# A change to a kernel

A Trainium2 kernel in raw Bass. Each change is traced through the code before it is run; then its result is given, and at the end why.

## The inputs

From the reference program:

~~~python
kernel_name = 'mk_adj_ffn_d1_adj_r2_9f2adb'
~~~

The reference program's inputs, by name, type and shape:

~~~text
x: float32 [2048, 512]
adj: float32 [2048, 2048]
L0_gnn_W_seq: float32 [512, 512]
L0_gnn_a1: float32 [32]
L0_gnn_a2: float32 [32]
L0_gnn_W_out: float32 [512, 512]
L0_gnn_b_out: float32 [512]
L0_ffn_proj: float32 [512, 16]
L0_ffn_C1: float32 [16, 256]
L0_ffn_Win1: float32 [513, 256]
L0_ffn_Wout1: float32 [2048, 256]
L0_ffn_C2: float32 [16, 256]
L0_ffn_Win2: float32 [2049, 256]
L0_ffn_Wout2: float32 [512, 256]
~~~

## The kernel

This version passes the check below. Parts that the changes do not touch are left out, as marked.

~~~python
from contextlib import ExitStack
import concourse.bass as bass
from concourse import mybir
F32 = mybir.dt.float32
F32R = mybir.dt.float32r
BF16 = mybir.dt.bfloat16
F8 = mybir.dt.float8e4
I8 = mybir.dt.int8
I32 = mybir.dt.int32
ALU = mybir.AluOpType
ACT = mybir.ActivationFunctionType
AX = mybir.AxisListType
P = 128
def gat_ffn(nc, x, adj_t, w_seq, a1, a2, w_out, b_out, proj, c1, win1, wout1_t, c2, win2, wout2_t, out):
    N, D = x.shape
    DH = a1.shape[0]
    H = D // DH
    T = N // P
    KD = D // P
    E, R = c1.shape
    KR = R // P
    O = win2.shape[0] - 1
    KO = O // P
    C = 4
    CT = N // C
    EPS = 1e-5
    EDGE = 8.0
    DV = DH + 1
# ... lines 29 to 34 left out
    BANKS = 8
# ... lines 36 to 45 left out
    with ExitStack() as ctx:
        def sem(name):
            return ctx.enter_context(nc.semaphore(name))
        psum = [ctx.enter_context(nc.psum_tensor(f"bank{b}", [P, 512], F32)) for b in range(BANKS)]
# ... lines 50 to 52 left out
        def place(name, shape, dt=F32, over=None):
            size = size_of[dt]
            for n in shape[1:]:
                size *= n
            size = -(-size // 32) * 32
            offset = at[0] if over is None else over
            if over is None:
                at[0] += size
            assert offset + size <= SBUF_END, (name, offset + size - SBUF_END)
            return nc.alloc_sbuf_tensor_at(name, shape, dt, offset=offset)
        ident = place("ident", [P, P])
        ROWS_AT = at[0]
        rows = place("rows", [P, T, D])
        x_rows = rows
        hidden = rows
# ... lines 68 to 83 left out
        sums = place("sums", [P, T, 2, DV])
        scaled = place("scaled", [P, T, 2, DH])
# ... lines 86 to 88 left out
        scale_n = place("scale_n", [P, T, 2])
        at[0] = SETUP_AT
        w_seq_sb = place("w_seq_sb", [P, KD, D])
        a12 = place("a12", [P, 2, DH])
        wa = place("wa", [P, KD, 2 * H])
        wa_prod = place("wa_prod", [P, 2, KD, D])
        adj_stage = place("adj_stage", [P, 2, N])
        xn = [place(f"xn{i}", [P, D]) for i in range(2)]
        xn_t = [place(f"xn_t{i}", [P, KD, P]) for i in range(2)]
        s1_t = place("s1_t", [H, N])
        stats = place("stats", [P, T, 6])
        mean_var = place("mean_var", [P, T, 2])
        std = place("std", [P, T])
        rstd = place("rstd", [P, T])
        smax = place("smax", [P, H])
        shifted = place("shifted", [P, 3, T, H])
        HALF = KR * CT
        z1_pre = place("z1_pre", [P, C, 2, HALF], F32, ROWS_AT)[:, :, 0, :].rearrange("p c (k n) -> p c k n", k=KR)
        z1_lo = place("z1_lo", [P, C, 2, HALF], F32R, ROWS_AT)[:, :, 0, :].rearrange("p c (k n) -> p c k n", k=KR)
        z1_hi = place("z1_hi", [P, C, 2, HALF], F32R, ROWS_AT)[:, :, 1, :].rearrange("p c (k n) -> p c k n", k=KR)
        xn2_lo = place("xn2_lo", [P, C, 2, HALF], F32R, ROWS_AT)[:, 0:KD // KR, 1, :]\
            .rearrange("p c (k n) -> p c k n", k=KR)
        TH = T // 2
        ENT = 4 * TH * E
        ent_names = ("z", "sq", "rest", "sorted", "sorted2", "cum", "cum2", "mean",
                     "msq", "root", "tau", "pick", "a")
        ent = {n: place(f"ent_{n}", [P, TH, E], F32, ROWS_AT + 8 * HALF * (2 + i // 8) + 4 * HALF + ENT * (i % 8))
               for i, n in enumerate(ent_names)}
        at[0] = SEQ_AT
        STAGE_AT = at[0]
        PIECE = 2 * D
        stage = [place(f"stage{i}", [P, PIECE]) for i in range(2)]
        W_OUT_AT = at[0]
        w_out_hi = place("w_out_hi", [P, KD, D], F32R)
        w_out_lo = place("w_out_lo", [P, KD, D], F32R)
        b_hi = place("b_hi", [1, D], F32R)
        b_lo = place("b_lo", [1, D], F32R)
        ones = place("ones", [1, P], F32R)
# ... lines 127 to 133 stand in the diff
        c_raw = place("c_raw", [3 * E, 2, R])
        assert at[0] <= EDGES_AT
        at[0] = EDGES_AT
        x2 = place("x2", [P, T, D])
        win1_hi = place("win1_hi", [P, KD, R], F32R)
        win1_lo = place("win1_lo", [P, KD, R], F32R)
        wout1_hi = place("wout1_hi", [P, KR, O], F32R)
        wout1_lo = place("wout1_lo", [P, KR, O], F32R)
        win2_hi = place("win2_hi", [P, KO, R], F32R)
        win2_lo = place("win2_lo", [P, KO, R], F32R)
        a_all = place("a_all", [P, T, 3 * E], F32R)
        u_sb = place("u_sb", [P, T, E])
        c_hl = place("c_hl", [3 * E, 2, R], F32R)
        k_int = place("k_int", [P, E], I32)
        k_row = place("k_row", [P, E])
        inv_k = place("inv_k", [P, E])
        col = {n: place(f"col_{n}", [P, TH]) for n in ("sum", "mean", "var", "std", "rstd", "max", "support", "tau")}
        stats2 = place("stats2", [P, T, 6])
        mean_var2 = place("mean_var2", [P, T, 2])
        std2 = place("std2", [P, T])
        rstd2 = place("rstd2", [P, T])
        WORK_AT = at[0]
        hq = [place(f"hq{i}", [P, D]) for i in range(2)]
        h_hi = [place(f"h_hi{i}", [P, KD, P], F32R) for i in range(2)]
        h_lo = [place(f"h_lo{i}", [P, KD, P], F32R) for i in range(2)]
        y_exp = place("y_exp", [P, 2, D])
        x_plus = place("x_plus", [P, 2, D])
        xn2 = [place(f"xn2_{i}", [P, D]) for i in range(2)]
        xn2_hi = place("xn2_hi", [P, KD, CT], F32R)
        HR = 4
        a_col = place("a_col", [P, T // C, 3 * E], F32, W_OUT_AT + 8 * KD * D + 4 * CT)
        gate2 = place("gate2", [P, KR, CT], F32, STAGE_AT)
        out_rows = place("out_rows", [P, 2, D], F32, STAGE_AT + 4 * KR * CT)
        at[0] = WORK_AT
        z_tmp = place("z_tmp", [P, KR, CT])
        z2_hi = place("z2_hi", [P, KR, CT], F32R)
        z2_lo = place("z2_lo", [P, KR, CT], F32R)
        h_full = [place(f"h_full{i}", [P, CT]) for i in range(2)]
        hr_hi = [place(f"hr_hi{i}", [P, CT], F32R) for i in range(HR)]
        hr_lo = [place(f"hr_lo{i}", [P, CT], F32R) for i in range(HR)]
        a_t = place("a_t", [3 * E, CT], F32R, W_OUT_AT + 8 * KD * D)
# ... lines 175 to 196 left out
        def stage_of(n):
            hi = pieces[n][1]
# ... lines 199 to 233 left out
        scale_ready = sem("scale_ready")
        scaled_ready = sem("scaled_ready")
        head_done = sem("head_done")
# ... lines 237 to 240 left out
        small_ready = sem("small_ready")
        hq_in = [sem(f"hq_in{i}") for i in range(2)]
        h_turned = sem("h_turned")
# ... lines 244 to 255 left out
        xn2_ready = sem("xn2_ready")
        xn2_turned = sem("xn2_turned")
        xn2_hi_ready = sem("xn2_hi_ready")
        xn2_lo_ready = sem("xn2_lo_ready")
        u_done = sem("u_done")
        u_ready = sem("u_ready")
        z1_pre_done = sem("z1_pre_done")
# ... lines 263 to 277 left out
        z1_hi_ready = sem("z1_hi_ready")
        z1_ready = sem("z1_ready")
# ... lines 280 to 295 left out
        def _(sp):
            for i in range(2):
                sp.sem_inc(out_saved[i], 16)
# ... lines 299 to 305 left out
            with sp.Fori(1, T // 2) as tp:
                for i in range(2):
                    sp.wait_ge(edges_ready, 2 * tp + i - 1)
                    sp.sem_inc(sp_passed_waits)
# ... lines 310 to 321 left out
            with sp.Fori(1, H // 2) as hp:
                for i in range(2):
                    sp.wait_ge(neg_cut, SIGNS + T * (2 * hp + i - 1))
                    sp.sem_inc(sp_passed_waits)
# ... lines 326 to 333 left out
            sp.wait_ge(vals_ready, H)
            for n in range(W_OUT_PIECES):
                load_piece(n)
            sp.dma_start(proj_sb[:], proj.rearrange("(k p) n -> p k n", p=P)).then_inc(small_in, 16)
# ... lines 338 to 340 left out
            sp.wait_ge(neg_cut, SIGNS + T * H)
            sp.wait_ge(pos_dve, N_PDVE * H)
            sp.wait_ge(pos_pool, N_POOL * H)
            for q in range(2):
                sp.dma_start(x2[:, q * TQ:(q + 1) * TQ, :], x_view[:, q * TQ:(q + 1) * TQ, :]).then_inc(x2_in[q], 16)
            sp.wait_ge(head_done, ONE + H)
            def load_hidden(tp):
                for i in range(2):
                    if tp > 0:
                        sp.wait_ge(h_turned, 2 * tp + i - 1)
                    sp.dma_start(hq[i][:], hidden[:, 2 * tp + i, :]).then_inc(hq_in[i], 16)
            load_hidden(0)
            for s in range(3):
                sp.dma_start(c_raw[s * E:(s + 1) * E, 0, :], c1).then_inc(small_in, 16)
                sp.dma_start(c_raw[s * E:(s + 1) * E, 1, :], c2).then_inc(small_in, 16)
            load_piece(W_OUT_PIECES)
            for tp in range(1, T // 2):
                load_hidden(tp)
                load_piece(W_OUT_PIECES + tp)
                if tp in (1, 2):
                    q = 1 + tp
                    sp.dma_start(x2[:, q * TQ:(q + 1) * TQ, :], x_view[:, q * TQ:(q + 1) * TQ, :]).then_inc(x2_in[q], 16)
            for n in range(W_OUT_PIECES + T // 2, len(pieces)):
                load_piece(n)
            with sp.Fori(0, T // 2) as tp:
                for i in range(2):
                    sp.wait_ge(o_ready, ONE + 2 * tp + i + 1)
                    sp.sem_inc(sp_passed_waits)
# ... lines 369 to 372 left out
        TPC = T // C
# ... lines 374 to 380 left out
        def _(pool):
            pool.sem_inc(head_done, ONE)
            nc.gpsimd.memset(ident[:], 1.0).then_inc(ident_ready, 1)
# ... lines 384 to 387 left out
            nc.gpsimd.partition_all_reduce(guard[:], smax[:], P, bass.bass_isa.ReduceOp.max).then_inc(guard_ready, 1)
            def cut_pos(h, j):
# ... lines 390 to 395 left out
                nc.gpsimd.tensor_tensor(m[:, 1, :].bitcast(I32), edges[:, j, :].bitcast(I32), m[:, 0, :].bitcast(I32),
                                        ALU.subtract).then_inc(pos_pool, 1)
            def combine(h):
                pool.wait_ge(scale_ready, h + 1)
                nc.gpsimd.tensor_tensor(scaled[:], sums[:, :, :, 0:DH], scale_n[:].unsqueeze(3).to_broadcast([P, T, 2, DH]),
                                        ALU.mult).then_inc(scaled_ready, 1)
                pool.wait_ge(scaled_ready, h + 1)
                nc.gpsimd.tensor_tensor(hidden[:, :, bass.ds(DH * h, DH)], scaled[:, :, 0, :], scaled[:, :, 1, :],
                                        ALU.add).then_inc(head_done, 1)
            def lo_piece(n):
                pool.wait_ge(w_hi_ready, n + 1)
                nc.gpsimd.tensor_tensor(pieces[n][2], stage_of(n), pieces[n][1].bitcast(F32), ALU.subtract)\
                    .then_inc(w_lo_ready, 1)
            def head(h, is_last):
                for j in range(GROUP, T):
                    cut_pos(h, j)
# ... lines 412 to 421 stand in the diff
            with pool.Fori(0, H - 1) as h:
                head(h, False)
            head(H - 1, True)
            nc.gpsimd.iota(k_int[:], pattern=[[1, E]], base=1, channel_multiplier=0).then_inc(k_ready, 1)
            for n in range(W_OUT_PIECES, len(pieces)):
                lo_piece(n)
            for c in range(C):
                pool.wait_ge(a_ready, (c * TPC) // TH + 1)
                if c > 0:
                    pool.wait_ge(a_turned, c)
                nc.gpsimd.tensor_copy(a_col[:], a_all[:, c * TPC:(c + 1) * TPC, :].bitcast(F32)).then_inc(a_col_ready, 1)
        @block.scalar
        def _(act):
            act.sem_inc(seq_ready, ONE)
            act.sem_inc(gate2_ready, ONE)
            act.sem_inc(h_full_ready, ONE)
            act.wait_ge(dve_step, T + 1 + T)
            nc.scalar.activation(std[:], mean_var[:, :, 1], ACT.Sqrt).then_inc(std_ready, 1)
            def copy_xn_t(t, i):
                act.wait_ge(xn_turned, t + 1)
                act.wait_ge(proj_done, t + 1)
                nc.scalar.activation(xn_t[i][:].rearrange("p k n -> p (k n)"), psum[i][:, :], ACT.Copy).then_inc(xn_t_ready, 1)
            def adj_tile(tp, i):
                act.wait_ge(adj_in[i], 16 * tp + 16)
                nc.scalar.activation(edges[:, bass.ds(2 * tp + i, 1), :].rearrange("p a n -> p (a n)"), adj_stage[:, i, :],
                                     ACT.Copy, scale=EDGE).then_inc(edges_ready, 1)
# ... lines 448 to 467 left out
            def sign(h, i, j):
# ... lines 469 to 471 left out
                nc.scalar.activation(signs[:, j % SIGNS, :], s1_bc[i][:], ACT.Sign,
                                     bias=s12[:, j, bass.ds(H + h, 1)]).then_inc(signs_act, 1)
# ... lines 474 to 488 left out
            wait_s1(H // 2 - 1, 1)
            def hi_piece(n):
                act.wait_ge(piece_in[n % 2], 16 * (n // 2 + 1))
                nc.scalar.activation(pieces[n][1], stage_of(n), ACT.Copy).then_inc(w_hi_ready, 1)
            for j in range(T):
                sign(H - 1, 1, j)
                if j >= T - W_OUT_PIECES:
                    hi_piece(j - (T - W_OUT_PIECES))
            def copy_h_hi(t, i):
                act.wait_ge(h_turned, t + 1)
                act.wait_ge(y_done, t + 1)
                nc.scalar.activation(flat_kn(h_hi[i][:]), psum[i][:, :], ACT.Copy).then_inc(h_hi_ready, 1)
            def exp_y(t, i):
                act.wait_ge(y_done, 2 + t + 1)
                act.wait_ge(x2_ready, t + 1)
# ... lines 504 to 531 stand in the diff
                    act.wait_ge(z1_pre_done, KR * q + k + 1)
                    nc.scalar.activation(z1_pre[:, q, k, :], psum[6][:, :], ACT.Copy).then_inc(z1_pre_ready, 1)
            def ent_root(half, which):
                if which == 0:
                    act.wait_ge(var_ready, half + 1)
                    nc.scalar.activation(col["std"][:], col["var"][:], ACT.Sqrt).then_inc(var_std_ready, 1)
                else:
                    act.wait_ge(delta_ready, half + 1)
                    nc.scalar.activation(ent["root"][:], ent["msq"][:], ACT.Sqrt).then_inc(root_ready, 1)
            act.sem_inc(y_low_ready, 2)
# ... lines 542 to 557 stand in the diff
                n += 1
            def copy_a_t(c):
                act.wait_ge(a_turned, c + 1)
                nc.scalar.activation(a_t[:], psum[0][0:3 * E, :], ACT.Copy).then_inc(a_t_ready, 1)
            def chunk(c, first, is_last):
                for o in range(KO):
# ... lines 564 to 566 left out
                    nc.scalar.activation(h_full[o % 2][:], psum[1 + o % 3][:, :], ACT.Gelu).then_inc(h_full_ready, 1)
                    if o in GATE2_AT:
# ... lines 569 to 572 left out
                        nc.scalar.activation(gate2[:, k, :], psum[0][:, :], ACT.Copy).then_inc(gate2_ready, 1)
# ... lines 574 to 583 left out
        def _(dve):
            dve.sem_inc(s12_ready, ONE)
            steps = [0]
            def step(instruction):
                steps[0] += 1
                instruction.then_inc(dve_step, 1)
                dve.wait_ge(dve_step, steps[0])
            for q in range(4):
                dve.wait_ge(x_in[q], 16)
                with dve.Fori(q * TQ, (q + 1) * TQ) as t:
                    nc.vector.bn_stats(stats[:, bass.ds(t, 1), :].rearrange("p a s -> p (a s)"),
                                       x_rows[:, bass.ds(t, 1), :].rearrange("p a s -> p (a s)")).then_inc(dve_step, 1)
# ... lines 596 to 610 left out
            for s in range(2):
                nc.vector.tensor_reduce(wa[:, :, s * H:(s + 1) * H], wa_prod[:, s].rearrange("p k (h d) -> p k h d", d=DH),
                                        AX.X, ALU.add).then_inc(wa_ready, 1)
            def norm(t, i):
                nc.vector.tensor_scalar(xn[i][:], x_rows[:, bass.ds(t, 1), :].rearrange("p a s -> p (a s)"),
                                        mean_var[:, bass.ds(t, 1), 0:1].rearrange("p a s -> p (a s)"),
                                        rstd[:, bass.ds(t, 1)], ALU.subtract, ALU.mult).then_inc(xn_ready, 1)
            def evict_scores(t, i):
# ... lines 619 to 621 left out
                nc.vector.tensor_copy(s1_t[:, bass.ds(P * t, P)], psum[6 + i][0:H, 0:P]).then_inc(s12_ready, 1)
# ... lines 623 to 634 left out
            nc.vector.tensor_scalar(neg_s2[:], s2_all, -1.0, None, ALU.mult).then_inc(shifted_ready, 1)
            dve.wait_ge(guard_ready, 1)
            guard_bc = guard[:].unsqueeze(1).to_broadcast([P, T, H])
            nc.vector.tensor_tensor(shifted[:, 0], s2_all, guard_bc, ALU.subtract).then_inc(shifted_ready, 1)
# ... lines 639 to 642 left out
            SPLIT, SCALE = 5, 3
            def split_values(h, i, base):
# ... lines 645 to 649 left out
                nc.vector.tensor_tensor(
                    weighted[:, :, :, 0:DH], seq[:, :, bass.ds(DH * h, DH)].unsqueeze(2).to_broadcast([P, T, 2, DH]),
                    wt.unsqueeze(3).to_broadcast([P, T, 2, DH]), ALU.mult).then_inc(dve_step, 1)
                nc.vector.tensor_copy(weighted[:, :, :, DH], wt).then_inc(dve_step, 1)
# ... lines 654 to 656 left out
                nc.vector.tensor_tensor(r, w, v[:, :, 0, :], ALU.subtract).then_inc(dve_step, 1)
# ... lines 658 to 660 left out
                nc.vector.tensor_tensor(v[:, :, 2, :], r, v[:, :, 1, :], ALU.subtract).then_inc(vals_ready, 1)
# ... lines 662 to 678 left out
            def empty_banks(h, base):
                dve.wait_ge(head_done, ONE + h)
                for b in range(BANKS):
                    dve.wait_ge(bank_passed, BANKS * (2 + NG * h + NG - 1) + b + 1)
                    nc.vector.tensor_reduce(
                        sums[:, b * Q_PER_BANK:(b + 1) * Q_PER_BANK].rearrange("p q s d -> p (q s) d"),
                        psum[b][:, 0:2 * Q_PER_BANK * SIDE].rearrange("p (g a d) -> p g d a", a=PART, d=DV),
                        AX.X, ALU.add).then_inc(bank_free, 1)
                dve.wait_ge(bank_free, BANKS * (h + 2))
                rs = row_scale[:, :, bass.ds(h, 1), :].rearrange("p t a s -> p t (a s)")
                nc.vector.tensor_tensor(den2[:], sums[:, :, :, DH], rs, ALU.mult).then_inc(dve_step, 1)
                dve.wait_ge(dve_step, base + 1)
                nc.vector.tensor_reduce(den[:], den2[:], AX.X, ALU.add).then_inc(dve_step, 1)
# ... lines 692 to 694 left out
                nc.vector.tensor_tensor(scale_n[:], rs, rden[:].unsqueeze(2).to_broadcast([P, T, 2]), ALU.mult)\
                    .then_inc(scale_ready, 1)
            def wait_s1(hp, i):
                dve.wait_ge(s1_in[i], 16 * hp + 16)
            dve.sem_inc(neg_cut, SIGNS)
            dve.sem_inc(bank_free, BANKS)
# ... lines 701 to 707 left out
            def head(h, hp_next, i, is_last):
# ... lines 709 to 714 left out
                if not is_last:
# ... lines 716 to 718 left out
                empty_banks(h, SETUP_STEPS + SPLIT + (SPLIT + SCALE) * h + (0 if is_last else SPLIT))
            def split_next(h, i):
                dve.wait_ge(bank_passed, BANKS * (NG * h + 2))
                split_values(h + 1, 1 - i, SETUP_STEPS + SPLIT + (SPLIT + SCALE) * h)
            with dve.Fori(0, H // 2 - 1) as hp:
                for i in range(2):
# ... lines 725 to 740 stand in the diff
                dve.wait_ge(h_hi_ready, t + 1)
                nc.vector.tensor_tensor(flat_kn(h_lo[i][:]), psum[i][:, :], flat_kn(h_hi[i][:]).bitcast(F32), ALU.subtract)\
                    .then_inc(h_lo_ready, 1)
            def add_x(t, i):
                row = x2[:, bass.ds(t, 1), :].rearrange("p a s -> p (a s)")
                dve.wait_ge(y_low_ready, 2 + t + 1)
                dve.wait_ge(x2_ready, t + 1)
                nc.vector.scalar_tensor_tensor(out=x_plus[:, i, :], in0=psum[2 + i][:, :], scalar=0.0, in1=row,
                                               op0=ALU.max, op1=ALU.add).then_inc(x_plus_ready, 1)
                dve.wait_ge(y_exp_ready, t + 1)
                dve.wait_ge(x_plus_ready, 2 + t + 1)
                nc.vector.scalar_tensor_tensor(out=row, in0=y_exp[:, i, :], scalar=-1.0, in1=x_plus[:, i, :],
# ... lines 753 to 794 stand in the diff
            def step(instruction):
                ent_steps[0] += 1
                instruction.then_inc(ent_step, 1)
                dve.wait_ge(ent_step, ent_steps[0])
            def over_e(a):
                return a.unsqueeze(2).to_broadcast([P, TH, E])
            def over_t(a):
                return a.unsqueeze(1).to_broadcast([P, TH, E])
            def ent_constants():
                dve.wait_ge(k_ready, 1)
                step(nc.vector.tensor_copy(k_row[:], k_int[:]))
                step(nc.vector.memset(keep[:], 1.0))
                step(nc.vector.reciprocal(inv_k[:], k_row[:]))
                step(nc.vector.memset(keep[:, :, 0:1], 0.0))
            def ent_norm(half):
                dve.wait_ge(u_ready, TH // TPC * (half + 1))
                u = u_sb[:, half * TH:(half + 1) * TH, :]
                step(nc.vector.tensor_reduce(col["sum"][:], u, AX.X, ALU.add))
                step(nc.vector.tensor_scalar(col["mean"][:], col["sum"][:], 1.0 / E, None, ALU.mult))
                step(nc.vector.tensor_tensor(e["z"], u, over_e(col["mean"][:]), ALU.subtract))
                step(nc.vector.tensor_tensor(e["sq"], e["z"], e["z"], ALU.mult))
                step(nc.vector.tensor_reduce(col["sum"][:], e["sq"], AX.X, ALU.add))
                nc.vector.tensor_scalar(col["var"][:], col["sum"][:], 1.0 / E, EPS, ALU.mult, ALU.add).then_inc(var_ready, 1)
            def ent_sort(half):
# ... lines 819 to 833 left out
                step(nc.vector.tensor_tensor(e["sorted2"], e["sorted"], e["sorted"], ALU.mult))
                kf = keep[:].rearrange("p t e -> p (t e)")
                step(nc.vector.tensor_tensor_scan(flat["cum"], kf, flat["sorted"], 0.0, ALU.mult, ALU.add))
                step(nc.vector.tensor_tensor_scan(flat["cum2"], kf, flat["sorted2"], 0.0, ALU.mult, ALU.add))
                step(nc.vector.tensor_tensor(e["mean"], e["cum"], over_t(inv_k[:]), ALU.mult))
                step(nc.vector.tensor_tensor(e["msq"], e["cum2"], over_t(inv_k[:]), ALU.mult))
                step(nc.vector.tensor_tensor(e["cum"], e["mean"], e["mean"], ALU.mult))
                step(nc.vector.tensor_tensor(e["msq"], e["msq"], e["cum"], ALU.subtract))
                step(nc.vector.tensor_tensor(e["msq"], over_t(inv_k[:]), e["msq"], ALU.subtract))
                nc.vector.tensor_scalar(e["msq"], e["msq"], 0.0, None, ALU.max).then_inc(delta_ready, 1)
            def ent_values(half):
                dve.wait_ge(root_ready, half + 1)
                step(nc.vector.tensor_tensor(e["tau"], e["mean"], e["root"], ALU.subtract))
                step(nc.vector.tensor_tensor(e["sq"], e["tau"], e["sorted"], ALU.is_le))
                step(nc.vector.tensor_reduce(col["support"][:], e["sq"], AX.X, ALU.add))
                step(nc.vector.tensor_tensor(e["pick"], over_t(k_row[:]), over_e(col["support"][:]), ALU.is_equal))
                step(nc.vector.tensor_tensor(e["pick"], e["pick"], e["tau"], ALU.mult))
                step(nc.vector.tensor_reduce(col["tau"][:], e["pick"], AX.X, ALU.add))
                step(nc.vector.tensor_tensor(e["z"], e["z"], over_e(col["tau"][:]), ALU.subtract))
                step(nc.vector.tensor_scalar(e["z"], e["z"], 0.0, None, ALU.max))
                step(nc.vector.tensor_tensor(e["a"], e["z"], e["z"], ALU.mult))
                a = a_all[:, half * TH:(half + 1) * TH, :]
                step(nc.vector.tensor_copy(a[:, :, 0:E], e["a"]))
                step(nc.vector.tensor_copy(a[:, :, 2 * E:3 * E], e["a"]))
                nc.vector.tensor_tensor(a[:, :, E:2 * E], e["a"], a[:, :, 0:E].bitcast(F32), ALU.subtract).then_inc(a_ready, 1)
# ... lines 859 to 874 stand in the diff
                                               scalar=bias1[:, k:k + 1], in1=psum[0][:, :],
                                               op0=ALU.add, op1=ALU.mult).then_inc(z1_tmp_ready, 1)
            def split_z1(c):
                hi, lo = (z[:, bass.ds(c, 1), :, :].rearrange("p a k n -> p (a k) n") for z in (z1_hi, z1_lo))
                dve.wait_ge(z1_tmp_ready, KR * (c + 1))
                nc.vector.tensor_copy(hi, z_tmp[:]).then_inc(z1_hi_ready, 1)
                dve.wait_ge(z1_hi_ready, c + 1)
                nc.vector.tensor_tensor(lo, z_tmp[:], hi.bitcast(F32), ALU.subtract).then_inc(z1_ready, 1)
            def start_z2(c):
                dve.wait_ge(gate2_ready, ONE + KR * (c + 1))
                dve.wait_ge(h_used, HR + KO * (c + 1))
                for k in range(KR):
                    nc.vector.scalar_tensor_tensor(out=z_tmp[:, k, :], in0=psum[4 + k][:, :], scalar=bias2[:, k:k + 1],
                                                   in1=gate2[:, k, :], op0=ALU.add, op1=ALU.mult).then_inc(z2_tmp_ready, 1)
            def split_z2(c):
                dve.wait_ge(z2_tmp_ready, ONE + KR * (c + 1))
                dve.wait_ge(o_done, ONE + TPC * c)
                nc.vector.tensor_copy(z2_hi[:], z_tmp[:]).then_inc(z2_hi_ready, 1)
                dve.wait_ge(z2_hi_ready, c + 1)
                nc.vector.tensor_tensor(z2_lo[:], z_tmp[:], z2_hi[:].bitcast(F32), ALU.subtract).then_inc(z2_ready, 1)
            def rows_out(c, t):
                n = TPC * c + t
                dve.wait_ge(o_done, ONE + n + 1)
                dve.wait_ge(out_saved[t % 2], 16 + 16 * ((TPC // 2) * c + t // 2))
                nc.vector.tensor_tensor(out_rows[:, t % 2, :], psum[6 + t % 2][:, :],
                                        x2[:, bass.ds(n, 1), :].rearrange("p a s -> p (a s)"), ALU.add).then_inc(o_ready, 1)
# ... lines 901 to 908 left out
            def chunk(c, first, is_last):
                if not first:
                    dve.wait_ge(z1_ready, c + 1)
                    start_z2(c - 1)
                for o in range(KO):
# ... lines 914 to 920 left out
                    if o in GATE1_AT and not is_last:
                        k = GATE1_AT[o]
                        if k == 0:
                            dve.wait_ge(z1_ready, c + 1)
# ... lines 925 to 929 left out
            dve.sem_inc(h_split, 2)
            dve.sem_inc(z2_tmp_ready, ONE)
            dve.sem_inc(o_ready, ONE)
            dve.wait_ge(z1_pre_ready, KR * C)
# ... lines 934 to 945 left out
        def _(pe):
            mm = nc.tensor.matmul
# ... lines 948 to 961 left out
            pe.sem_inc(proj_done, 2)
# ... lines 963 to 978 left out
            def group(h, i, g):
# ... lines 980 to 987 left out
                for b in range(BANKS):
                    if g == 0:
                        pe.wait_ge(bank_free, BANKS * h + b + 1)
                    if g == 0 or b == 0:
                        pe.sem_inc(pe_passed_waits)
# ... lines 993 to 1001 left out
            pe.sem_inc(bank_passed, 2 * BANKS)
# ... lines 1003 to 1007 left out
            HI_LO = ((0, 0), (1, 0), (0, 1))
            def turn_h(t, i, saved):
                pe.wait_ge(hq_in[i], saved)
                pe.wait_ge(h_lo_ready, t + 1)
                for k in range(KD):
                    m = nc.tensor.transpose(psum[i][:, k * P:(k + 1) * P], hq[i][:, k * P:(k + 1) * P], ident[:])
                m.then_inc(h_turned, 1)
            def out_project(t, i):
                pe.wait_ge(h_lo_ready, 2 + t + 1)
                pe.wait_ge(x_plus_ready, t + 1)
                left, right = (h_hi[i], h_lo[i]), (w_out_hi, w_out_lo)
                for k in range(KD):
                    for l, r in HI_LO:
# ... lines 1021 to 1035 stand in the diff
                    pe.wait_ge(z1_pre_ready, KR * q + r)
                for k in range(KD):
                    for l, s in HI_LO:
                        rhs = xn2_lo[:, k // KR, k % KR, :] if s else xn2_hi[:, k, :]
# ... lines 1040 to 1080 stand in the diff
                for t in range(TPC):
                    m = nc.tensor.transpose(psum[0][0:3 * E, t * P:(t + 1) * P], a_col[:, t, :], ident[:])
                m.then_inc(a_turned, 1)
            def gate(which, r, done):
                mm(psum[0][:, :], c_hl[:, which, r * P:(r + 1) * P], a_t[:], start=True, stop=True).then_inc(done, 1)
            def gate1(c, r):
# ... lines 1087 to 1091 left out
            def final(c, t):
                pe.wait_ge(z2_ready, c + 1)
                pe.wait_ge(o_ready, ONE + TPC * c + max(t - 1, 0))
                left, right = (z2_hi, z2_lo), (wout2_hi, wout2_lo)
                for k in range(KR):
                    for l, s in HI_LO:
                        m = mm(psum[6 + t % 2][:, :], left[l][:, k, t * P:(t + 1) * P], right[s][:, k, :],
                               start=(k == 0 and l == s), stop=(k == KR - 1 and s == 1))
                m.then_inc(o_done, 1)
            def chunk(c, first, is_last):
                z1 = [z[:, bass.ds(c, 1), :, :].rearrange("p a k n -> p (a k) n") for z in (z1_hi, z1_lo)]
                def up(o):
                    if o == 0:
                        pe.wait_ge(z1_ready, c + 1)
                    pe.wait_ge(h_full_ready, ONE + KO * c + max(o - 2, 0))
                    if first and o % (PIECE // P) == 0:
                        pe.wait_ge(w_lo_ready, WIN1_PIECES + KR * (o // (PIECE // P) + 1))
                    pe.sem_inc(pe_passed_waits)
                    left = (wout1_hi, wout1_lo)
                    for k in range(KR):
                        for l, s in HI_LO:
                            m = mm(psum[1 + o % 3][:, :], left[l][:, k, o * P:(o + 1) * P], z1[s][:, k, :],
# ... lines 1114 to 1148 left out
            pe.sem_inc(h_used, HR)
            pe.sem_inc(o_done, ONE)
# ... lines 1151 to 1180 left out
~~~

## The check

Each version is built for the chip and then run in the instruction-level simulator with its race detector on. The run must end, and the outputs must be finite and agree with the reference within bounds. A version can fail by a data race, a semaphore race, a deadlock, NaN or inf, wrong values, a read of memory that it has not written, or a refusal by the build. The simulator fills memory that was never written with NaN and refuses most reads of bytes that still belong to an earlier tile. The race detector takes semaphore waits and drains, with what follows from them, as order. Queue order serves between TensorE's matmuls and transposes, except in the row-tile case below; on another engine it does not order a compute instruction's write after an earlier compute instruction's read, whatever the distance. It also counts as data races, when nothing orders them, two engines on one PSUM bank and 32-partition quadrant, reads included; two matmuls from different row tiles of one tiling mode into one bank and quadrant; and two Pool instructions in which different Q7 cores both read or both write the same 16 partitions, the cores being counted from each operand's start partition. A wait on an engine's compute instruction covers its earlier compute instructions. Most reads of SBUF or PSUM bytes last written under another tensor's name are refused, padding included.

## Change 1, to the kernel above

~~~diff
--- before.py
+++ after.py
@@ -127,7 +127,6 @@
         wout2_hi = place("wout2_hi", [P, KR, D], F32R, W_OUT_AT)
         wout2_lo = place("wout2_lo", [P, KR, D], F32R, W_OUT_AT + 4 * KR * D)
         proj_sb = place("proj_sb", [P, KD, E])
-        proj_hl = place("proj_hl", [P, KD, 2, E], F32R)
         bias1 = place("bias1", [P, KR])
         bias2 = place("bias2", [P, KR])
         keep = place("keep", [P, TH, E])
@@ -412,10 +411,10 @@
                 if is_last:
                     for n in range(W_OUT_PIECES):
                         lo_piece(n)
-                if not is_last:
+                else:
                     for j in range(GROUP):
                         cut_pos(h + 1, j)
-                combine(h)
+                    combine(h)
             pool.wait_ge(edges_ready, T)
             for j in range(GROUP):
                 cut_pos(0, j)
@@ -504,28 +503,35 @@
                 nc.scalar.activation(y_exp[:, i, :], psum[2 + i][:, :], ACT.Relu, scale=-1.0).then_inc(y_low_ready, 1)
                 act.wait_ge(y_low_ready, 2 + t + 1)
                 nc.scalar.activation(y_exp[:, i, :], y_exp[:, i, :], ACT.Exp, scale=-1.0).then_inc(y_exp_ready, 1)
+            def copy_xn2_hi(n, i, column):
+                act.wait_ge(xn2_turned, 2 + n + 1)
+                nc.scalar.activation(xn2_hi[:, :, bass.ds(column, P)], psum[4 + i][:, :].rearrange("p (k n) -> p k n", k=KD),
+                                     ACT.Copy).then_inc(xn2_hi_ready, 1)
             def project_quarter(q):
                 with act.Fori(q * TPC // 2, (q + 1) * TPC // 2 - (q == C - 1)) as tp:
                     for i in range(2):
-                        copy_h_hi(2 * tp + i + 1, 1 - i)
-                        exp_y(2 * tp + i, i)
+                        t = 2 * tp + i
+                        copy_h_hi(t + 1, 1 - i)
+                        exp_y(t, i)
+                        if q > 0:
+                            copy_xn2_hi(t - TPC, i, P * (t - q * TPC))
                 if q == C - 1:
                     copy_h_hi(T - 1, 1)
-                    exp_y(T - 2, 0)
-                    exp_y(T - 1, 1)
-            def norm_quarter(q):
+                    for i in range(2):
+                        exp_y(T - 2 + i, i)
+                        copy_xn2_hi(T - 2 + i - TPC, i, P * (TPC - 2 + i))
+            def deviation(q):
                 act.wait_ge(var2_ready, q + 1)
                 ts = slice(q * TPC, (q + 1) * TPC)
                 nc.scalar.activation(std2[:, ts], mean_var2[:, ts, 1], ACT.Sqrt).then_inc(std2_ready, 1)
-                if q > 0:
-                    act.wait_ge(z1_pre_done, KR * q)
+            def norm_quarter(q):
                 for t in range(TPC):
-                    act.wait_ge(xn2_turned, 2 + q * TPC + t + 1)
-                    nc.scalar.activation(xn2_hi[:, :, t * P:(t + 1) * P], psum[4 + t % 2][:, :].rearrange("p (k n) -> p k n", k=KD),
-                                         ACT.Copy).then_inc(xn2_hi_ready, 1)
+                    copy_xn2_hi(q * TPC + t, t % 2, t * P)
             def z1_pre_quarter(q):
                 for k in range(KR):
                     if k == 1:
+                        if q == C - 1:
+                            ent_root(0, 1)
                         act.wait_ge(u_done, q + 1)
                         nc.scalar.activation(u_sb[:, q * TPC:(q + 1) * TPC, :].rearrange("p t e -> p (t e)"),
                                              psum[7][:, 0:TPC * E], ACT.Copy).then_inc(u_ready, 1)
@@ -542,16 +548,16 @@
             copy_h_hi(0, 0)
             n = W_OUT_PIECES
             for q in range(C):
+                if q > 1:
+                    z1_pre_quarter(q - 2)
                 project_quarter(q)
+                deviation(q)
                 for _ in range(2):
                     hi_piece(n)
                     n += 1
-                if q >= 1:
-                    norm_quarter(q - 1)
-                    z1_pre_quarter(q - 1)
+            z1_pre_quarter(C - 2)
+            norm_quarter(C - 1)
             ent_root(0, 0)
-            ent_root(0, 1)
-            norm_quarter(C - 1)
             z1_pre_quarter(C - 1)
             while n < len(pieces):
                 hi_piece(n)
@@ -725,16 +731,18 @@
                     head(2 * hp + i, hp + i, i, False)
             head(H - 2, H // 2 - 1, 0, False)
             head(H - 1, 0, 1, True)
-            steps[0] += (SPLIT + SCALE) * H
+            dve.wait_ge(scale_ready, H)
+            nc.vector.tensor_tensor(scaled[:], sums[:, :, :, 0:DH], scale_n[:].unsqueeze(3).to_broadcast([P, T, 2, DH]),
+                                    ALU.mult).then_inc(scaled_ready, 1)
+            dve.wait_ge(scaled_ready, H)
+            nc.vector.tensor_tensor(hidden[:, :, DH * (H - 1):DH * H], scaled[:, :, 0, :], scaled[:, :, 1, :], ALU.add)\
+                .then_inc(head_done, 1)
             dve.wait_ge(head_done, ONE + H)
             nc.vector.memset(ones[:].bitcast(F32), 1.0).then_inc(small_ready, 1)
             def small_parts():
                 dve.wait_ge(small_in, SMALL_LOADS)
-                nc.vector.tensor_copy(proj_hl[:, :, 0, :], proj_sb[:]).then_inc(small_ready, 1)
                 nc.vector.tensor_copy(c_hl[:], c_raw[:]).then_inc(small_ready, 1)
-                dve.wait_ge(small_ready, 3)
-                nc.vector.tensor_tensor(proj_hl[:, :, 1, :], proj_sb[:], proj_hl[:, :, 0, :].bitcast(F32), ALU.subtract)\
-                    .then_inc(small_ready, 1)
+                dve.wait_ge(small_ready, 2)
                 nc.vector.tensor_tensor(c_hl[2 * E:3 * E], c_raw[2 * E:3 * E], c_hl[2 * E:3 * E].bitcast(F32), ALU.subtract)\
                     .then_inc(small_ready, 1)
             def cut_h_lo(t, i):
@@ -753,42 +761,44 @@
                                                op0=ALU.add, op1=ALU.add).then_inc(x2_ready, 1)
                 dve.wait_ge(x2_ready, 2 + t + 1)
                 nc.vector.bn_stats(stats2[:, bass.ds(t, 1), :].rearrange("p a s -> p (a s)"), row).then_inc(stats2_ready, 1)
+            def norm(n, i):
+                dve.wait_ge(xn2_turned, n + 1)
+                nc.vector.tensor_scalar(xn2[i][:], x2[:, bass.ds(n, 1), :].rearrange("p a s -> p (a s)"),
+                                        mean_var2[:, bass.ds(n, 1), 0:1].rearrange("p a s -> p (a s)"),
+                                        rstd2[:, bass.ds(n, 1)], ALU.subtract, ALU.mult).then_inc(xn2_ready, 1)
+            def cut_xn2_lo(n, i, column):
+                dve.wait_ge(xn2_hi_ready, n + 1)
+                nc.vector.tensor_tensor(
+                    xn2_lo[:, :, :, bass.ds(column, P)], psum[4 + i][:, :].rearrange("p (c k n) -> p c k n", k=KR, n=P),
+                    xn2_hi[:, :, bass.ds(column, P)].bitcast(F32).rearrange("p (c k) n -> p c k n", k=KR), ALU.subtract)\
+                    .then_inc(xn2_lo_ready, 1)
             def project_quarter(q):
                 dve.wait_ge(x2_in[q], 16)
                 with dve.Fori(q * TPC // 2, (q + 1) * TPC // 2 - (q == C - 1)) as tp:
                     for i in range(2):
-                        cut_h_lo(2 * tp + i + 1, 1 - i)
-                        add_x(2 * tp + i, i)
+                        t = 2 * tp + i
+                        cut_h_lo(t + 1, 1 - i)
+                        if q > 0:
+                            norm(t - TPC, i)
+                        add_x(t, i)
+                        if q > 0:
+                            cut_xn2_lo(t - TPC, i, P * (t - q * TPC))
                 if q == C - 1:
                     cut_h_lo(T - 1, 1)
-                    add_x(T - 2, 0)
-                    add_x(T - 1, 1)
+                    for i in range(2):
+                        norm(T - 2 + i - TPC, i)
+                        add_x(T - 2 + i, i)
+                        cut_xn2_lo(T - 2 + i - TPC, i, P * (TPC - 2 + i))
+            def moments(q):
                 dve.wait_ge(stats2_ready, (q + 1) * TPC)
                 for t in range(q * TPC, (q + 1) * TPC):
                     nc.vector.bn_aggr(mean_var2[:, t, :], stats2[:, t, :]).then_inc(mean_var2_ready, 1)
                 dve.wait_ge(mean_var2_ready, (q + 1) * TPC)
                 ts = slice(q * TPC, (q + 1) * TPC)
                 nc.vector.tensor_scalar(mean_var2[:, ts, 1], mean_var2[:, ts, 1], EPS, None, ALU.add).then_inc(var2_ready, 1)
-            def norm_quarter(q):
-                ts = slice(q * TPC, (q + 1) * TPC)
                 dve.wait_ge(std2_ready, q + 1)
                 nc.vector.reciprocal(rstd2[:, ts], std2[:, ts]).then_inc(rstd2_ready, 1)
                 dve.wait_ge(rstd2_ready, q + 1)
-                def norm(t):
-                    n = q * TPC + t
-                    dve.wait_ge(xn2_turned, n + 1)
-                    nc.vector.tensor_scalar(xn2[t % 2][:], x2[:, n, :], mean_var2[:, n, 0:1], rstd2[:, n:n + 1],
-                                            ALU.subtract, ALU.mult).then_inc(xn2_ready, 1)
-                norm(0)
-                for t in range(TPC):
-                    if t + 1 < TPC:
-                        norm(t + 1)
-                    n = q * TPC + t
-                    dve.wait_ge(xn2_hi_ready, n + 1)
-                    nc.vector.tensor_tensor(
-                        xn2_lo[:, :, :, t * P:(t + 1) * P], psum[4 + t % 2][:, :].rearrange("p (c k n) -> p c k n", k=KR, n=P),
-                        xn2_hi[:, :, t * P:(t + 1) * P].bitcast(F32).rearrange("p (c k) n -> p c k n", k=KR), ALU.subtract)\
-                        .then_inc(xn2_lo_ready, 1)
             e = {n: v[:] for n, v in ent.items()}
             flat = {n: v[:].rearrange("p t e -> p (t e)") for n, v in ent.items()}
             ent_steps = [0]
@@ -859,16 +869,22 @@
             dve.sem_inc(x_plus_ready, 2)
             dve.sem_inc(x2_ready, 2)
             cut_h_lo(0, 0)
-            project_quarter(0)
-            small_parts()
-            for q in range(1, C):
+            for q in range(C):
                 project_quarter(q)
-                norm_quarter(q - 1)
-            ent_constants()
+                moments(q)
+                if q == 0:
+                    small_parts()
+                    ent_constants()
+            last = (C - 1) * TPC
+            for i in range(2):
+                norm(last + i, i)
             ent_norm(0)
+            for t in range(2, TPC + 2):
+                cut_xn2_lo(last + t - 2, t % 2, (t - 2) * P)
+                if t < TPC:
+                    norm(last + t, t % 2)
             ent_sort(0)
             ent_values(0)
-            norm_quarter(C - 1)
             def start_z1(c, k):
                 dve.wait_ge(gate1_done, KR * c + k + 1)
                 nc.vector.scalar_tensor_tensor(out=z_tmp[:, k, :], in0=z1_pre[:, bass.ds(c, 1), k, :].rearrange("p a n -> p (a n)"),
@@ -1021,15 +1037,25 @@
                         mm(psum[2 + i][:, :], left[l][:, k, :], right[r][:, k, :], start=(k == 0 and l == r), stop=False)
                 mm(psum[2 + i][:, :], ones[:], b_hi[:], start=False, stop=False)
                 mm(psum[2 + i][:, :], ones[:], b_lo[:], start=False, stop=True).then_inc(y_done, 1)
+            def turn_xn2(n, i):
+                pe.wait_ge(xn2_ready, n + 1)
+                pe.wait_ge(xn2_lo_ready, n + 1)
+                for k in range(KD):
+                    m = nc.tensor.transpose(psum[4 + i][:, k * P:(k + 1) * P], xn2[i][:, k * P:(k + 1) * P], ident[:])
+                m.then_inc(xn2_turned, 1)
             def project_quarter(q):
                 with pe.Fori(q * TPC // 2, (q + 1) * TPC // 2 - (q == C - 1)) as tp:
                     for i in range(2):
-                        turn_h(2 * tp + i + 1, 1 - i, 16 * (tp + i) + 16)
-                        out_project(2 * tp + i, i)
+                        t = 2 * tp + i
+                        turn_h(t + 1, 1 - i, 16 * (tp + i) + 16)
+                        out_project(t, i)
+                        if q > 0:
+                            turn_xn2(t - TPC, i)
                 if q == C - 1:
                     turn_h(T - 1, 1, 16 * (T // 2))
-                    out_project(T - 2, 0)
-                    out_project(T - 1, 1)
+                    for i in range(2):
+                        out_project(T - 2 + i, i)
+                        turn_xn2(T - 2 + i - TPC, i)
             def z1_pre_part(q, r):
                 left, right = (win1_hi, win1_lo), (xn2_hi, xn2_lo)
                 if KR * q + r > 0:
@@ -1040,41 +1066,38 @@
                         m = mm(psum[6][:, :], left[l][:, k, r * P:(r + 1) * P], rhs, start=(k == 0 and l == s),
                                stop=(k == KD - 1 and s == 1))
                 m.then_inc(z1_pre_done, 1)
-            def norm_quarter(q):
-                for t in range(TPC):
-                    n = q * TPC + t
-                    pe.wait_ge(xn2_ready, n + 1)
-                    if n >= 2:
-                        pe.wait_ge(xn2_lo_ready, n - 1)
-                    for k in range(KD):
-                        m = nc.tensor.transpose(psum[4 + t % 2][:, k * P:(k + 1) * P], xn2[t % 2][:, k * P:(k + 1) * P], ident[:])
-                    m.then_inc(xn2_turned, 1)
-                pe.wait_ge(xn2_lo_ready, (q + 1) * TPC)
+            def first_factor(q):
+                pe.wait_ge(xn2_lo_ready, 2 + (q + 1) * TPC)
                 pe.wait_ge(w_lo_ready, WIN1_PIECES)
                 z1_pre_part(q, 0)
                 if q > 0:
                     pe.wait_ge(u_ready, q)
                 for t in range(TPC):
+                    column = slice(t * P, (t + 1) * P)
                     for k in range(KD):
-                        for l, s in HI_LO:
-                            lhs = xn2_lo[:, k // KR, k % KR, t * P:(t + 1) * P] if l else xn2_hi[:, k, t * P:(t + 1) * P]
-                            m = mm(psum[7][:, t * E:(t + 1) * E], lhs, proj_hl[:, k, s, :], start=(k == 0 and l == s),
-                                   stop=(k == KD - 1 and s == 1))
+                        mm(psum[7][:, t * E:(t + 1) * E], xn2_hi[:, k, column].bitcast(F32), proj_sb[:, k, :],
+                           start=(k == 0), stop=False)
+                        m = mm(psum[7][:, t * E:(t + 1) * E], xn2_lo[:, k // KR, k % KR, column].bitcast(F32), proj_sb[:, k, :],
+                               start=False, stop=(k == KD - 1))
                 m.then_inc(u_done, 1)
                 z1_pre_part(q, 1)
             pe.sem_inc(h_lo_ready, 2)
             pe.sem_inc(y_done, 2)
             pe.sem_inc(xn2_turned, 2)
+            pe.sem_inc(xn2_lo_ready, 2)
             pe.wait_ge(bank_free, BANKS * (H + 1))
             turn_h(0, 0, 16)
             pe.wait_ge(w_lo_ready, W_OUT_PIECES)
             pe.wait_ge(small_ready, 1)
-            project_quarter(0)
-            pe.wait_ge(small_ready, 5)
-            for q in range(1, C):
+            for q in range(C):
                 project_quarter(q)
-                norm_quarter(q - 1)
-            norm_quarter(C - 1)
+                if q == 0:
+                    pe.wait_ge(small_ready, 3)
+                else:
+                    first_factor(q - 1)
+            for t in range(TPC):
+                turn_xn2((C - 1) * TPC + t, t % 2)
+            first_factor(C - 1)
             def turn_a(c):
                 pe.wait_ge(a_col_ready, c + 1)
                 pe.sem_inc(pe_passed_waits)
~~~

### Trace

1. The hunks in order.
 - SBUF: `proj_hl` goes.
 - Pool `head`: `combine(h)` runs only when not last.
 - ACT: `copy_xn2_hi` (psum[4+i] to `xn2_hi`) moves into `project_quarter` for q > 0. `deviation` is split off, and `z1_pre_quarter` and `ent_root` are reordered.
 - DVE: the last head's combine is added (`scaled`, `hidden`, `scaled_ready`, `head_done`), and `small_parts` loses two instructions.
 - DVE: `norm` and `cut_xn2_lo` move inside the projection loop, `moments` is split off, and the entmax order changes.
 - PE: `turn_xn2` moves inside the projection loop; `first_factor` multiplies float32 `xn2_hi` and `xn2_lo` by `proj_sb`; the `small_ready` wait goes from 5 to 3; `xn2_lo_ready` gets a preset of 2.

2. Sizes. `psum[4 + i][:, :]` viewed with k=KD and n=P gives KD = 4, so D = 512. `psum[6][:, :]` copied to a row of CT gives CT = 512, so N = 2048, T = 16, TPC = 4. `z1_pre_part` is called for r = 0 and 1, so KR = 2 and HALF = 1024 elements.

3. The last combine on DVE. Does it collide with Pool's combine of head H-2 on `scaled` or `hidden`? `empty_banks(H-1)` begins with `dve.wait_ge(head_done, ONE + h)`, which is ONE+H-1, so Pool's last add has completed. `scale_ready` at H covers `scale_n` and the earlier DVE write of `sums`. `scaled_ready` reaches H from Pool's H-1 increments plus one by DVE, and `head_done` reaches ONE+H the same way. The increments of the two engines are ordered by the wait, so this place closes.

4. `small_ready`. The memset gives 1, the `c_hl` copy 2, and the subtract 3. DVE waits for 2 before the subtract, and PE waits for 3 before `first_factor(0)`. `proj_sb` is DMA-written under its own name, and `small_in` was waited for in `small_parts` before those increments. This closes. The `bitcast(F32)` operands pair float32 with float32.

5. The banks 4 and 5 handshake. `turn_xn2(n)` waits for `xn2_lo_ready` n+1; with the preset of 2, that means cut n-2 is done for n ≥ 1 (n = 0 and 1 pass on the preset). That cut was DVE's last read of the bank, and it followed ACT's copy through `xn2_hi_ready`. `norm(n)` waits for `xn2_turned` n+1, with a preset of 2, so transpose n-2 has released `xn2[i]`. No conflict here.

6. `xn2_hi` lost its `z1_pre_done` wait. Can copy 4 overwrite what `first_factor(0)` still reads? PE issues `first_factor(0)` after `project_quarter(1)`, and `turn_xn2(4)` comes in `project_quarter(2)`. The Trainium skill's TensorE page states that matmuls start and complete in program order, so `xn2_turned` for n = 4 covers those reads. This closes, and the same chain protects `xn2_lo` against its own earlier readers.

7. Where does `xn2_lo` live? `place("xn2_lo", [P, C, 2, HALF], F32R, ROWS_AT)[:, 0:KD // KR, 1, :]` lies over `rows`, and `hidden = rows`. One row tile is 512 elements. The slice for c = 0 covers elements 1024 to 2047, which are hidden tiles 2 and 3. The slice for c = 1 covers elements 3072 to 4095, which are hidden tiles 6 and 7. One call of `cut_xn2_lo` writes both c and both k, so column 0 touches the first 128 elements of hidden tiles 2, 3, 6 and 7.

8. When are tiles 6 and 7 read? SP executes `sp.dma_start(hq[i][:], hidden[:, 2 * tp + i, :])` after `sp.wait_ge(h_turned, 2 * tp + i - 1)`. For tp = 3, tile 6 is issued after `h_turned` ≥ 5, that is after `turn_h(4)`. Tile 7 is issued after `h_turned` ≥ 6, that is after `turn_h(5)`.

9. When is `xn2_lo` first written? In the old order the first cut stood in `norm_quarter(0)`, after `project_quarter(1)`. That loop had ended with `cut_h_lo(8)`, whose PE transposes had waited for `hq_in` of tiles 6, 7 and 8. In the new order, for q = 1, tp = 2, i = 0, t is 4. DVE runs `cut_h_lo(5, 1)`, `norm(0, 0)`, `add_x(4, 0)` and `cut_xn2_lo(0, 0, 0)`. PE runs `turn_h(5)`, `out_project(4)`, `turn_xn2(0)`.

10. Does any wait behind that cut cover the loads of tiles 6 and 7? `cut_xn2_lo(0)` waits for `xn2_hi_ready` 1. ACT's copy waits for `xn2_turned` 3. PE's transpose waits for `xn2_ready` 1 and `xn2_lo_ready` 1, behind `turn_h(5)`, whose `hq_in[1]` value of 48 covers tiles 1, 3 and 5. `add_x(4)` waits only for projection, x2 and exp values. `hq_in[0]` for tile 6 is first waited for in `turn_h(6)`, in the next PE iteration, and tile 7 one later still. `x2_in[1]` was issued before the hidden loads. No edge runs from the completion of those two DMAs to the cut.

11. Could the opposite order hold, with the DMA waiting for the cut? SP's wait is only `h_turned` 5 or 6, which `turn_h(5)` satisfies before the cut. The DMA read of `hidden[:, 7, 0:128]` and the DVE write of the same bytes are therefore unordered both ways; tile 6 is likewise. The next cut, at t = 5, repeats this against tile 7.

12. Which symptom comes first? The load of tile 7 may start as soon as `turn_h(5)` ends, while the cut also needs the projection of tile 4, a transpose, and ACT's copy. The read thus probably comes before the write, with no wait between them. If SP were late, the DMA would read `xn2_lo` bytes under the name of `rows`, but the longer chain makes that less likely. The lines of `load_piece` are left out; they only delay SP and cannot order the cut.

13. The remaining places. The `ent` tiles lie on hidden tiles 10, 11, 14 and 15, and `z1_pre` chunk 0 on tiles 0 and 1. ACT writes `z1_pre` chunk 0 after PE's `project_quarter(1)`, so those hidden reads are over. `ent_norm(0)` waits for `u_ready` 2, which ACT supplies with `z1_pre_quarter(1)` before its last projection. No cycle shows.

14. Forecast: the early cuts of quarter 0 write hidden tiles 6 and 7 while SP's loads of them have no order against the write. This holds on every schedule, so the race detector should report the DMA read of `rows` against DVE's write of `xn2_lo`.

Verdict before the run: it fails with a data race (chance of passing: 4 in 100).

### Result

The version failed with a data race.

~~~text
RaceCondition: Single-core race (core 0)
WRITE(xn2_lo_98) without proper synchronization with prior op READ(rows_50) that updates hq_in0 to 64, but this WRITE only waited on hq_in0 >= 48. The prior op is SDMA packets on HWDGE queue of SP (qSPDynamicHW) engines 0,1,2,3,4,5,6,7,8,9,10,11,12,13,14,15 (#67 on engine 0).
Prior Instruction I-303 :  SP DMACopy wait:S[h_turned]>=5 out=[dt.float32@hq0_151_set:[[512, 128], [1, 512]]] in=[dt.float32@rows_50_set+3072:[[8192, 128], [1, 512]]] queue=qSPDynamicHW mode=Copy oob_is_err=True cce_op=AluOpType.bypass single_packet=False ant_dge_precooked=False  update:S[hq_in0]+=16
Current Instruction I-2507 : DVE TensorTensor out=[dt.float32r@xn2_lo_98_set:R[DVE_tmp_2518][[8192, 128], [2048, 2], [512, 2], [1, 128]]] in=[dt.float32@bank4_set:[[512, 128], [1, 512]], dt.float32@xn2_hi_161_set:R[DVE_tmp_2512][[2048, 128], [512, 4], [1, 128]]] op=AluOpType.subtract  update:S[xn2_lo_ready]++1
~~~

## Trying a fix

Steps 7 to 11 found this fault. I-303 is SP's load of tile 6 (`rows_50_set+3072` = 6 * 512), taking `hq_in0` to 64; I-2507 is `cut_xn2_lo`, ordered only by 48. Tile 7 needs the same wait on `hq_in[1]`; both precede DVE's quarter-1 loop.

~~~diff
--- before.py
+++ after.py
@@ -775,4 +775,7 @@
             def project_quarter(q):
                 dve.wait_ge(x2_in[q], 16)
+                if q == 1:
+                    for i in range(2):
+                        dve.wait_ge(hq_in[i], 16 * TPC)
                 with dve.Fori(q * TPC // 2, (q + 1) * TPC // 2 - (q == C - 1)) as tp:
                     for i in range(2):
~~~

Tiles 0 to 7 give four loads per semaphore, so 64 covers tiles 6 and 7. Their loads need `turn_h(5)`, which needs only cuts DVE has already made, so no cycle shows. The loads of tiles 8 and 9 follow `turn_xn2(0)`, which needs a norm behind the new waits, so the counts do not race. The remaining risk is the left-out `load_piece` waits or a second fault hidden by the first. Chance of passing: 85 in 100.

The patched version passed the check.

The run confirms that the two waits close the race and that no deadlock or second fault follows in the simulator; the patched version was not run on a chip. The patch cures the fault, since both loads complete before any moved cut. It also orders more than the race needs: `cut_h_lo(5, 1)`, `norm(0, 0)` and `add_x(4, 0)` now stand behind the loads of tiles 6 and 7, though of the first iteration's steps only `cut_xn2_lo(0, 0, 0)` needs them complete. No run tested either wait alone.

## Why change 1 failed

The rule is the check's: a compute engine's write needs a wait or an explicit drain that covers the earlier read. The Trainium skill's page "DMA: Bandwidth & Descriptors" states that only the full count of 16 shows that all of a DMA's data has landed. Before the change the first cut stood after `project_quarter(1)`, whose `turn_h(7)` waits for 64 on `hq_in[1]` and whose `turn_h(8)` waits for 80 on `hq_in[0]`; that protected the same placement. On a chip a late load would bring residuals into `hq` as hidden values. The hazard is real; how often it strikes is not run.

The trace in hindsight. The forecast was right; steps 7 to 10 decided it.

Step 5 is loose in "cut n-2 is done for n ≥ 1": preset 2 against a wait of n+1 requires n-1 cuts, so this holds from n = 2, as its own bracket on n = 0 and 1 implies; its conclusion stands.

Step 13's "tiles 10, 11, 14 and 15" needs E, which is 16 by the printed shape of `L0_ffn_C1`. Tile 7, the second unordered load, is not in the message; the patched version waits for both.

To carry over. When a write into a buffer laid over another tensor is moved earlier in a pipelined loop, list the tiles it covers and check that each earlier read of them, by an engine or a DMA, is covered by a wait or an explicit drain ahead of the first moved write to the same bytes; for a DMA a wait must rest on a full completion count, not a partial one.
